# A change to a kernel

A Trainium2 kernel in Tile for eight cores. Each change is traced through the code before it is run; then its result is given, and at the end why.

## The inputs

From the reference program:

~~~python
kernel_name = 'mk_macaron_d1_jaxref_r8_60d043'
_drawn_inputs = setup_float32
def setup_float32(seed: int=0):
    np.random.seed(seed)
    _w = jnp.asarray
    def _L0_attn_setup():
        import jax, jax.numpy as jnp
        import numpy as np
        B, N, DIM = (2, 256, 256)
        HEADS, DIM_HEAD, GQA = (16, 64, 4)
        KV_HEADS = HEADS // GQA
        DIM_INNER = HEADS * DIM_HEAD
        KV_INNER = KV_HEADS * DIM_HEAD
        THETA = 10000.0
        def _rotate_half(t):
            t1, t2 = jnp.split(t, 2, axis=-1)
            return jnp.concatenate([-t2, t1], axis=-1)
        key = jax.random.key(0)
        k1, k2, k3 = jax.random.split(key, 3)
        x = jax.random.normal(k1, (B, N, DIM), dtype=jnp.float32)
        gamma = jnp.ones((DIM,), dtype=jnp.float32)
        w_qkv = jax.random.normal(k2, (DIM, DIM_INNER + 2 * KV_INNER), dtype=jnp.float32) * DIM ** (-0.5)
        w_out = jax.random.normal(k3, (DIM_INNER, DIM), dtype=jnp.float32) * DIM_INNER ** (-0.5)
        return {'x': x, 'gamma': gamma, 'w_qkv': w_qkv, 'w_out': w_out}
    _L0_attn_in = _L0_attn_setup()
    def _L0_ffn_setup():
        import jax, jax.numpy as jnp
        import numpy as np
        DIM_IN = 256
        DIM_HIDDEN = 1024
        key = jax.random.key(0)
        k_x, k_g, k_u, k_d = jax.random.split(key, 4)
        s_in = 1.0 / np.sqrt(DIM_IN)
        s_hid = 1.0 / np.sqrt(DIM_HIDDEN)
        x = jax.random.normal(k_x, (4, 256, DIM_IN), dtype=jnp.float32)
        w_gate = jax.random.uniform(k_g, (DIM_HIDDEN, DIM_IN), jnp.float32, -s_in, s_in)
        w_up = jax.random.uniform(k_u, (DIM_HIDDEN, DIM_IN), jnp.float32, -s_in, s_in)
        w_down = jax.random.uniform(k_d, (DIM_IN, DIM_HIDDEN), jnp.float32, -s_hid, s_hid)
        return {'x': x, 'w_gate': w_gate, 'w_up': w_up, 'w_down': w_down}
    _L0_ffn_in = _L0_ffn_setup()
    _d = {'L0_attn_x': _L0_attn_in['x'], 'L0_attn_gamma': _L0_attn_in['gamma'], 'L0_attn_w_qkv': _L0_attn_in['w_qkv'], 'L0_attn_w_out': _L0_attn_in['w_out'], 'L0_ffn_w_gate': _L0_ffn_in['w_gate'], 'L0_ffn_w_up': _L0_ffn_in['w_up'], 'L0_ffn_w_down': _L0_ffn_in['w_down']}
    _x0 = _d['L0_attn_x']
    _d['L0_attn_x'] = jax.random.normal(jax.random.fold_in(jax.random.key(0), 1), (8, 256, 256), dtype=_x0.dtype)
    del _x0
    return _d
def setup_float32(seed=0):
    import zlib
    import numpy as np
    out = dict(_drawn_inputs(seed))
    spreads = {'L0_attn_gamma': (1.0, 0.2)}
    factors = {}
    for name, (base, spread) in spreads.items():
        noise = np.random.default_rng([zlib.crc32(name.encode()), seed]).standard_normal(out[name].shape)
        drawn = base * np.exp(spread * noise) if base else spread * noise
        out[name] = jnp.asarray(drawn.astype(out[name].dtype))
    for name, factor in factors.items():
        out[name] = (out[name] * factor).astype(out[name].dtype)
    return out
def setup_inputs():
    return {k: jnp.asarray(v).astype(jnp.bfloat16) for k, v in setup_float32(0).items()}
~~~

## The kernel

This version passes the check below.

~~~python
import itertools
import ml_dtypes
import numpy as np
from concourse import mybir
from concourse.libnrt import (
    PhysicalAddress,
    get_dma_mask_from_physical,
    logical_to_physical_core_id,
)
from concourse.masks import make_identity
BF = mybir.dt.bfloat16
F32 = mybir.dt.float32
ALU = mybir.AluOpType
ACT = mybir.ActivationFunctionType
ORDER = (
    "warm.PE.0 fill.PE bn10.V fill.PE fill.PE fill.PE bn11.V Tu.PE.1 fill.PE ag10.V fill.PE "
    "ag11.V fill.PE ve10.V fill.PE eTu.V fill.PE pw10.P Twg0a.PE.2 ve11.V bu.P Twg0b.PE pw11.P "
    "xn10.V T10.PE.3 ewg0.V Td.PE.4 eT10.A Twg1a.PE.5 eTd.A Twg1b.PE xn11.V gf00.PE.6 bd.P "
    "ewg1.V T11.PE.7 uf00.PE.1 sgf00.A gf01.PE.3 eT11.A hf00.V uf01.PE.2 sgf01.A gf10.PE.4 "
    "hf01.V dn10a.PE.0 sgf10.A uf10.PE.5 dn10b.PE wrk.P hf10.V gf11.PE.6 bn20.V uf11.PE.7 "
    "sgf11.A ag20.V xg20.V pw20.P dn11a.PE.1 tbE.A hf11.V rh20.P T20.PE.3 rf20.P rb20.PE.2 "
    "eT20.V dn11b.PE cs0.V x10.A q00.PE.4 bn21.V k0.PE.5 ag21.V eq00.A xg21.V pw21.P q01.PE.6 "
    "ek0.A qc00.V rh21.P T21.PE.7 qs00.P rb21.PE.3 x11.A v0.PE.2 eT21.V eq01.A t20.V q10.PE.0 "
    "t10.V ev0.A qs01.P cs1.V q11.PE.4 eq10.A ks0.V k1.PE.5 kc0.V eq11.A qc01.V rf21.P v1.PE.1 "
    "qc10.V qs10.P ek1.A S000.PE.76 qc11.V ev1.A qs11.V S010.PE.23 t11.V x000.A t21.V S100.PE.04 "
    "x020.A m00.P kc1.V S110.PE.51 ks1.V x010.A m02.V av00.PE.7 x030.A S101.PE.26 m01.P rc00.V "
    "x130.A on00.V av02.PE.3 m03.V x120.A ot00.PE.7 av01.PE.1 rc02.V eo00.V x101.A on02.V "
    "av03.PE.5 pj00.PE.7 x111.A rc03.V rc01.V m10.P S111.PE.32 on03.V x100.A on01.V m11.P "
    "ot03.PE.6 x110.A ot01.PE.5 av10.PE.1 eo03.V x121.A eo01.V ot02.PE.0 av11.PE.4 rc10.V eo02.V "
    "pj01.PE x131.A on10.V m12.P pj02.PE rc11.V tbS.A ot10.PE.6 on11.V pj03.PE m13.P av12.PE.5 "
    "eo10.V bn30.V ot11.PE.3 av13.PE.0 rc12.V ag30.V pj10.PE.1 on12.V x20.A eo11.A ve30.V rc13.V "
    "ot12.PE.2 xm30.V pw30.P pj11.PE on13.V eo12.A T30.PE.4 flag1.V rb30.PE.6 ot13.PE.7 et30.A "
    "pj12.PE eo13.V flagm.PE.5 eT30.V pj13.PE flag2.V gs00.PE.3 bn31.V gs01.PE.2 ag31.V x21.A "
    "ve31.V sgs00.A pw31.P xm31.V us00.PE.0 sgs01.A us01.PE.4 hs00.V T31.PE.7 rb31.PE.6 hs01.V "
    "et31.A dn30a.PE.5 eT31.V dn30b.PE yo0.V "
)
TAIL = (
    "gs10.PE.1 us10.PE.3 sgs10.A gs11.PE.2 hs10.V ubs11.PE.0 sgs11.A uas11.PE.7 dn31p.PE.4 "
    "has11.V hbs11.V dn31q.PE dn31r.PE yo1.V "
)
def input_shard_spec():
    eight = ("core_a", "core_b", "hbm")
    return {
        "L0_attn_x": (eight, None, None),
        "L0_ffn_w_up": (eight, None),
        "L0_ffn_w_down": (None, eight),
    }
def _consts():
    inv = 10000.0 ** (-(np.arange(0, 64, 2, dtype=np.float32) / 64))
    fr = inv[np.arange(128) % 32][:, None] * np.arange(256, dtype=np.float32)[None, :]
    mask = (np.arange(128)[:, None] <= np.arange(128)[None, :]).astype(np.float32)
    return np.concatenate([np.cos(fr), np.sin(fr), mask], axis=1).astype(ml_dtypes.bfloat16)
def kernel(tc, ins, outs):
    nc = tc.nc
    x_d = ins["L0_attn_x"]
    out = outs[0]
    cst_d = nc.inline_tensor(_consts(), name="rope_consts")
    S2 = range(2)
    with (
        tc.sbuf_pool(name="w", bufs=1) as wp,
        tc.psum_pool(name="ps", bufs=1) as pp,
    ):
        def sb(shape, name, dt=BF):
            return wp.tile(shape, dt, name=name)
        def sb2(shape, name, dt=BF):
            return [sb(shape, f"{name}{s}", dt) for s in S2]
        banks = []
        turn = itertools.cycle(range(8))
        def bank(shape, name, dt=F32):
            k = banks.pop(0) if banks else next(turn)
            return pp.tile(shape, dt, name=name, tag=f"b{k}", bufs=1)
        xin = sb([128, 2, 256], "xin")
        wg = sb([128, 8, 256], "wg")
        wu = sb([128, 256], "wu")
        wd = sb([128, 2, 128], "wd")
        uT = sb([128, 2, 128], "uT")
        dT = sb([128, 256], "dT")
        wqkv = sb([128, 2, 1536], "wqkv")
        wo = sb([128, 8, 256], "wo")
        cst = sb([128, 640], "cst")
        gam = sb([128, 256], "gam")
        wgT = sb([128, 2, 1024], "wgT")
        wuT = sb([128, 8, 256], "wuT")
        wdT = sb([128, 8, 256], "wdT")
        wrk = sb([128, 2, 4, 64], "wrk")
        ident = sb([128, 128], "ident")
        ident2 = sb([128, 128], "ident2")
        mhalf = sb([128, 1], "mhalf", F32)
        V = sb([128, 2, 4, 65], "V")
        warm = sb([128, 512], "warm")
        trig2 = cst[:, 0:512].rearrange("p (k t) -> p k t", k=2)
        mask = cst[:, 512:640]
        RMAX = (4 * 1e-5 / 2.56e26) ** -0.5
        wg_d = ins["L0_ffn_w_gate"][:, :].rearrange("(t p) d -> p t d", p=128)
        wo_d = ins["L0_attn_w_out"][:, :].rearrange("(i s kv d) c -> s i d kv c", i=2, s=2, kv=4, d=64)
        gam_d = ins["L0_attn_gamma"][:].unsqueeze(0).to_broadcast([128, 256])
        wqkv_d = ins["L0_attn_w_qkv"][:, :].rearrange("(c p) h -> p c h", p=128)
        nc.sync.dma_start(out=xin[:], in_=x_d[0].rearrange("(s p) d -> p s d", p=128))
        nc.scalar.dma_start(out=wu[:], in_=ins["L0_ffn_w_up"][:, :])
        nc.sync.dma_start(out=wg[:, 0:4, :], in_=wg_d[:, 0:4, :])
        nc.sync.dma_start(out=wg[:, 4:8, :], in_=wg_d[:, 4:8, :])
        nc.sync.dma_start(
            out=wd[:], in_=ins["L0_ffn_w_down"][:, :].rearrange("(c p) h -> p c h", p=128)
        )
        nc.sync.dma_start(out=gam[:], in_=gam_d)
        nc.scalar.preload_act_table(ACT.Silu)
        def later_loads(after):
            loads = [
                nc.sync.dma_start(out=wqkv[:, :, 1024:1536], in_=wqkv_d[:, :, 1024:1536]),
                nc.sync.dma_start(out=cst[:], in_=cst_d[:, :]),
                nc.sync.dma_start(out=wqkv[:, :, 0:1024], in_=wqkv_d[:, :, 0:1024]),
            ]
            for s in S2:
                for i in S2:
                    loads.append(nc.sync.dma_start(
                        out=wo[s * 64 : s * 64 + 64, :, :].rearrange("d (kv i) c -> i d kv c", i=2)[i],
                        in_=wo_d[s, i],
                    ))
            for ld in loads:
                tc.add_manual_dep(
                    ld.ins, after.ins.name,
                    mybir.DependencyInfo(mybir.DependencyClass.Sync, mybir.DependencyReason.DATA),
                    reason="behind the broadcasts")
        NEAR, FAR = range(1, 4), range(4, 8)
        gat = [[sb([128, len(g), 256], f"gat{s}{k}") for k, g in enumerate((NEAR, FAR))] for s in S2]
        landing = [wuT[:], wdT[:]] + [g[:] for p in gat for g in p]
        yo = sb2([128, 256], "yo")
        x1 = sb2([128, 256], "x1")
        x2 = sb2([128, 256], "x2", F32)
        xT1 = sb2([128, 2, 128], "xT1")
        xT2 = sb2([128, 2, 128], "xT2")
        xT3 = sb2([128, 2, 128], "xT3")
        xTc = sb2([128, 2, 128], "xTc")
        rw = sb2([128, 1], "rw", F32)
        rh = {f"{n}{s}": sb([128, 1], f"rh{n}{s}") for n in "23" for s in S2}
        csr = sb2([128, 2, 128], "csr")
        h1 = sb2([128, 8, 128], "h1")
        h2 = sb2([128, 8, 128], "h2")
        qb = sb2([128, 8, 128], "qb")
        kb = sb2([128, 4, 128], "kb")
        qc = sb2([128, 8, 128], "qc")
        qs = sb2([128, 8, 128], "qs")
        kc = sb2([128, 2, 128], "kc")
        ks = sb2([128, 2, 128], "ks")
        t1 = sb2([128, 4, 128], "t1")
        t2 = sb2([128, 4, 128], "t2")
        oT = sb2([128, 8, 128], "oT")
        stt = {f"{n}{s}": sb([128, 6], f"st{n}{s}", F32) for n in "123" for s in S2}
        mvt = {f"{n}{s}": sb([128, 2], f"mv{n}{s}", F32) for n in "123" for s in S2}
        vet = {f"{n}{s}": sb([128, 1], f"ve{n}{s}", F32) for n in "123" for s in S2}
        rst = {f"{n}{s}": sb([128, 1], f"rs{n}{s}", F32) for n in "123" for s in S2}
        xnt = {f"{n}{s}": sb([128, 256], f"xn{n}{s}") for n in "123" for s in S2}
        B = {}
        Pt = {}
        on = {}
        rcall = sb([128, 2, 16], "rcall", F32)
        def copy(e, dst, src):
            return (nc.vector.tensor_copy if e == "V" else nc.scalar.copy)(dst, src)
        def mul(o, a, b, e="V"):
            (nc.gpsimd if e == "P" else nc.vector).tensor_tensor(out=o, in0=a, in1=b, op=ALU.mult)
        def trig(t, s, n):
            return csr[s][:, t, :].unsqueeze(1).to_broadcast([128, n, 128])
        STEP = {}
        SPLIT = ("s11",)
        def step(name, fn):
            STEP[name] = fn
        def f_warm(e):
            B["warm"] = w = bank([128, 512], "warmps")
            for _ in range(4):
                nc.tensor.matmul(w[:], lhsT=warm[:, 0:128], rhs=warm[:], start=True, stop=True)
        step("warm", f_warm)
        step("fill", lambda e: nc.tensor.matmul(
            B["warm"][:, 0:128], lhsT=warm[:, 0:128], rhs=warm[:, 0:128], start=True, stop=True))
        def mk_share(k, src, own, every, sem):
            def tr(e):
                B["T" + k] = tp = bank([128, 256], "T" + k, BF)
                for c in S2:
                    nc.tensor.transpose(tp[:, c * 128 : c * 128 + 128], src[c], ident[:])
            def ev(e):
                i = copy(e, own, B["T" + k][:])
                if k == "d":
                    later_loads(i)
            def send(e):
                inc = cc.remote_dma_broadcast_einops(
                    every[:], own, remote_sem=cc.sems[sem], repeat="R p f -> S p R f")
                cc.wait_inc(cc.sems[sem], inc, acquire=[every[:]])
            step("T" + k, tr)
            step("eT" + k, ev)
            step("b" + k, send)
        mk_share("u", [wu[:, 0:128], wu[:, 128:256]], uT[:].rearrange("p c q -> p (c q)"), wuT, 4)
        mk_share("d", [wd[:, 0, :], wd[:, 1, :]], dT[:], wdT, 5)
        def ln_src(n, s):
            return xin[:, s, :] if n == "1" else B[f"y{1 if n == '2' else 2}{s}"][:]
        def mk_ln(n, s):
            i = f"{n}{s}"
            src = lambda: ln_src(n, s)
            st, mv, ve, rs, xn = stt[i], mvt[i], vet[i], rst[i], xnt[i]
            dst = {"1": xT1, "2": xT2, "3": xTc}[n][s]
            step("bn" + i, lambda e: nc.vector.bn_stats(out=st[:], in_=src()))
            step("ag" + i, lambda e: nc.vector.bn_aggr(out=mv[:], in_=st[:]))
            if n != "2":
                step("ve" + i, lambda e: nc.vector.tensor_scalar_add(ve[:], mv[:, 1:2], 1e-5))
            if n == "1":
                step("xn" + i, lambda e: nc.vector.tensor_scalar(
                    out=xn[:], in0=src(), scalar1=mv[:, 0:1], scalar2=rs[:, 0:1],
                    op0=ALU.subtract, op1=ALU.mult))
            if n == "2":
                step("xg" + i, lambda e: nc.vector.scalar_tensor_tensor(
                    out=xn[:], in0=src(), scalar=mv[:, 0:1], in1=gam[:],
                    op0=ALU.subtract, op1=ALU.mult))
                step("rf" + i, lambda e: nc.gpsimd.tensor_scalar_min(rs[:], rw[s][:], RMAX))
                step("rh" + i, lambda e: nc.gpsimd.tensor_scalar_min(rh[i][:], rw[s][:], RMAX))
            if n == "3":
                step("xm" + i, lambda e: nc.vector.tensor_scalar(
                    out=xn[:], in0=x2[s][:], scalar1=mv[:, 0:1], scalar2=None, op0=ALU.subtract))
            pw_out = {"1": lambda: rs, "2": lambda: rw[s], "3": lambda: rh[i]}[n]()
            pw_in = mv[:, 1:2] if n == "2" else ve[:]
            step("pw" + i, lambda e: nc.gpsimd.tensor_tensor(
                out=pw_out[:], in0=pw_in, in1=mhalf[:], op=ALU.pow))
            def tr(e):
                B["T" + i] = tp = bank([128, 2, 128], "T" + i, BF)
                for c in S2:
                    nc.tensor.transpose(tp[:, c, :], xn[:, c * 128 : c * 128 + 128], ident[:])
            def rb(e):
                B["rb" + i] = bank([128, 128], "rb" + i)
                nc.tensor.matmul(
                    B["rb" + i][:], lhsT=rh[i][:, 0:1].to_broadcast([128, 128]), rhs=ident[:],
                    start=True, stop=True)
            step("T" + i, tr)
            step(("et" if n == "3" else "eT") + i, lambda e: copy(e, dst[:], B["T" + i][:]))
            if n != "1":
                step("rb" + i, rb)
            if n == "2":
                step(f"cs{s}", lambda e: nc.vector.tensor_tensor(
                    out=csr[s][:], in0=trig2[:, :, s * 128 : s * 128 + 128],
                    in1=B["rb" + i][:].unsqueeze(1).to_broadcast([128, 2, 128]), op=ALU.mult))
            if n == "3":
                step("eT" + i, lambda e: nc.vector.tensor_tensor(
                    out=xT3[s][:], in0=xTc[s][:], in1=B["rb" + i][:].unsqueeze(1).to_broadcast([128, 2, 128]),
                    op=ALU.mult))
        for n in "123":
            for s in S2:
                mk_ln(n, s)
        def mk_wgu(k, w, wT, half):
            i = f"w{k}{half}"
            def tr(tiles):
                def f(e):
                    if tiles[0] == 0:
                        B[i] = bank([128, 2, 4, 128], i, BF)
                    for c in S2:
                        for t in tiles:
                            nc.tensor.transpose(
                                B[i][:, c, t, :], w[:, half * 4 + t, c * 128 : c * 128 + 128], ident[:])
                return f
            step("T" + i + "a", tr((0, 1)))
            step("T" + i + "b", tr((2, 3)))
            step("e" + i, lambda e: copy(
                e, wT[:, :, half * 512 : half * 512 + 512],
                B[i][:].rearrange("p c t q -> p c (t q)")))
        for half in S2:
            mk_wgu("g", wg, wgT, half)
        w_g = lambda t, c: wgT[:, c, t * 128 : t * 128 + 128]
        w_u = lambda t, c: wuT[:, t, c * 128 : c * 128 + 128]
        def mk_up(nm, s, xT, h, j):
            i = f"{nm}{s}{j}"
            sg = sb([128, 4, 128], "sg" + i)
            def proj(k, w, a0, n):
                def f(e):
                    B[k + i] = p = bank([128, n, 128], k + i)
                    for a in range(n):
                        t = j * 4 + a0 + a
                        for c in S2:
                            nc.tensor.matmul(
                                p[:, a, :], lhsT=w(t, c), rhs=xT[:, c, :],
                                start=(c == 0), stop=(c == 1))
                return f
            def prod(k, a0, n):
                return lambda e: mul(
                    h[:, j * 4 + a0 : j * 4 + a0 + n, :], B[k + i][:], sg[:, a0 : a0 + n, :])
            step("g" + i, proj("g", w_g, 0, 4))
            step("sg" + i, lambda e: nc.scalar.activation(out=sg[:], in_=B["g" + i][:], func=ACT.Silu))
            if i in SPLIT:
                for k, a0 in (("ua", 0), ("ub", 2)):
                    step(k + i, proj(k, w_u, a0, 2))
                    step("h" + k[1] + i, prod(k, a0, 2))
            else:
                step("u" + i, proj("u", w_u, 0, 4))
                step("h" + i, prod("u", 0, 4))
        for s in S2:
            for j in S2:
                mk_up("f", s, xT1[s], h1[s], j)
                mk_up("s", s, xT3[s], h2[s], j)
        def down(y, h, half, first):
            for t in range(half * 4, half * 4 + 4):
                nc.tensor.matmul(y, lhsT=h[:, t, :], rhs=wdT[:, t, :], start=(first and t == 0), stop=(t == 7))
        def mk_down(s):
            def a1(e):
                B[f"y1{s}"] = bank([128, 256], f"y1{s}")
                y = B[f"y1{s}"][:]
                nc.tensor.matmul(y, lhsT=ident2[:], rhs=xin[:, s, :], start=True, stop=False)
                down(y, h1[s], 0, False)
            def a3(e):
                B[f"y3{s}"] = bank([128, 256], f"y3{s}")
                down(B[f"y3{s}"][:], h2[s], 0, True)
            def part(tiles):
                def f(e):
                    if tiles[0] == 0:
                        B["y31"] = bank([128, 256], "y31")
                    for t in tiles:
                        nc.tensor.matmul(
                            B["y31"][:], lhsT=h2[1][:, t, :], rhs=wdT[:, t, :], start=(t == 0), stop=(t == 7))
                return f
            if s == 1:
                for k, tiles in (("p", (0, 1, 2, 3)), ("q", (4, 5)), ("r", (6, 7))):
                    step("dn31" + k, part(tiles))
            step(f"dn1{s}a", a1)
            step(f"dn1{s}b", lambda e: down(B[f"y1{s}"][:], h1[s], 1, False))
            if s == 0:
                step("dn30a", a3)
                step("dn30b", lambda e: down(B["y30"][:], h2[0], 1, True))
            step(f"yo{s}", lambda e: nc.vector.scalar_tensor_tensor(
                out=yo[s][:], in0=B[f"y3{s}"][:], scalar=0.5, in1=x2[s][:], op0=ALU.mult, op1=ALU.add))
            step(f"x1{s}", lambda e: nc.scalar.activation(
                out=x1[s][:], in_=B[f"y1{s}"][:], func=ACT.Copy, scale=0.5))
            step(f"x2{s}", lambda e: nc.scalar.copy(x2[s][:], B[f"y2{s}"][:]))
        def f_wrk(e):
            for c in S2:
                wk = wqkv[:, c, 1024:1280].rearrange("p (v h d) -> p v h d", v=4, h=2)
                wr = wrk[:, c, :, :].rearrange("p v (h d) -> p v h d", h=2)
                nc.gpsimd.tensor_scalar_mul(wr[:, :, 0, :], wk[:, :, 1, :], -1.0)
                nc.gpsimd.tensor_copy(wr[:, :, 1, :], wk[:, :, 0, :])
        step("wrk", f_wrk)
        def mk_qkv(s):
            def k_(e):
                B[f"k{s}"] = kp = bank([128, 4, 128], f"kp{s}")
                for i in range(4):
                    for c in S2:
                        if i < 2:
                            w = wqkv[:, c, 1024 + i * 128 : 1024 + i * 128 + 128]
                        else:
                            w = wrk[:, c, 2 * (i - 2) : 2 * (i - 2) + 2, :]
                        nc.tensor.matmul(
                            kp[:, i, :], lhsT=w, rhs=xT2[s][:, c, :], start=(c == 0), stop=(c == 1))
            def q_(hf):
                def f(e):
                    B[f"q{s}{hf}"] = qp = bank([128, 4, 128], f"qp{s}{hf}")
                    for i in range(4):
                        t = hf * 4 + i
                        for c in S2:
                            nc.tensor.matmul(
                                qp[:, i, :], lhsT=wqkv[:, c, t * 128 : t * 128 + 128],
                                rhs=xT2[s][:, c, :], start=(c == 0), stop=(c == 1))
                return f
            def v_(e):
                B[f"v{s}"] = vp = bank([128, 4, 64], f"vp{s}")
                for c in S2:
                    nc.tensor.matmul(
                        vp[:], lhsT=xT2[s][:, c, :], rhs=wqkv[:, c, 1280:1536],
                        start=(c == 0), stop=(c == 1))
            step(f"k{s}", k_)
            step(f"ek{s}", lambda e: copy(e, kb[s][:], B[f"k{s}"][:]))
            step(f"t1{s}", lambda e: mul(t1[s][:], kb[s][:], trig(0, s, 4)))
            step(f"t2{s}", lambda e: mul(t2[s][:], kb[s][:], trig(1, s, 4)))
            step(f"kc{s}", lambda e: nc.vector.tensor_tensor(
                out=kc[s][:], in0=t1[s][:, 0:2, :], in1=t2[s][:, 2:4, :], op=ALU.add))
            step(f"ks{s}", lambda e: nc.vector.tensor_tensor(
                out=ks[s][:], in0=t2[s][:, 0:2, :], in1=t1[s][:, 2:4, :], op=ALU.subtract))
            step(f"v{s}", v_)
            def ev(e):
                o, i_, sc = V[:, s, :, 0:64], B[f"v{s}"][:], rst[f"2{s}"][:, 0:1]
                if e == "V":
                    nc.vector.tensor_scalar_mul(o, i_, sc)
                else:
                    nc.scalar.activation(out=o, in_=i_, func=ACT.Copy, scale=sc)
            step(f"ev{s}", ev)
            for hf in S2:
                sl = slice(hf * 4, hf * 4 + 4)
                step(f"q{s}{hf}", q_(hf))
                step(f"eq{s}{hf}", lambda e, hf=hf, sl=sl: copy(e, qb[s][:, sl, :], B[f"q{s}{hf}"][:]))
                step(f"qc{s}{hf}", lambda e, sl=sl: mul(qc[s][:, sl, :], qb[s][:, sl, :], trig(0, s, 4), e))
                step(f"qs{s}{hf}", lambda e, sl=sl: mul(qs[s][:, sl, :], qb[s][:, sl, :], trig(1, s, 4), e))
        def STEP_score(s, u, kt, row_max=None):
                i = f"{s}{u}{kt}"
                sp = [bank([128, 4, 128], f"S{i}{r}") for r in S2]
                for n, (kk, qq) in enumerate(((kc, qc), (ks, qs))):
                    for r in S2:
                        rows = slice(r * 64, r * 64 + 64)
                        nc.tensor.matmul(
                            sp[r][:], lhsT=kk[kt][rows, u, :], rhs=qq[s][rows, u::2, :],
                            start=(n == 0), stop=(n == 1 and row_max is None))
                for r in S2:
                    B[f"S{s}{2 * u + r}{kt}"] = sp[r]
                    if row_max is not None:
                        nc.tensor.matmul(
                            sp[r][:], lhsT=ones[0:16, :], rhs=row_max(2 * u + r), start=False, stop=True)
        def mk_score(s, u, kt):
            step(f"S{s}{u}{kt}", lambda e: STEP_score(s, u, kt))
        def mk_exp(s, kv, kt):
            i = f"{s}{kv}{kt}"
            p = Pt[s, kv, kt] = sb([128, 4, 128], "P" + i)
            step("x" + i, lambda e: nc.scalar.activation(
                out=p[:], in_=B["S" + i][:], func=ACT.Exp, scale=0.125))
            def m(e):
                if e == "P":
                    nc.gpsimd.affine_select(
                        out=p[:], in_=p[:], pattern=[[0, 4], [1, 128]], compare_op=ALU.is_ge,
                        fill=0.0, base=0, channel_multiplier=-1)
                else:
                    mul(p[:], p[:], mask.unsqueeze(1).to_broadcast([128, 4, 128]))
            if kt == s:
                step(f"m{s}{kv}", m)
        def mk_av(s, kv):
            i = f"{s}{kv}"
            rc = rcall[:, s, 4 * kv : 4 * kv + 4].unsqueeze(2)
            o = on[s, kv] = sb([128, 4, 64], "on" + i)
            def av(e):
                B["av" + i] = a = bank([128, 4, 65], "av" + i)
                for j in range(4):
                    for kt in range(s + 1):
                        nc.tensor.matmul(
                            a[:, j, :], lhsT=Pt[s, kv, kt][:, j, :], rhs=V[:, kt, kv, :],
                            start=(kt == 0), stop=(kt == s))
            def ot(e):
                B["ot" + i] = tp = bank([128, 2, 128], "ot" + i, BF)
                for j in S2:
                    nc.tensor.transpose(tp[:, j, :], o[:, 2 * j : 2 * j + 2, :], ident[:])
            def pj(e):
                if kv == 0:
                    B[f"y2{s}"] = bank([128, 256], f"y2{s}")
                y = B[f"y2{s}"][:]
                if kv == 0:
                    nc.tensor.matmul(y, lhsT=ident[:], rhs=x1[s][:], start=True, stop=False)
                for t in (2 * kv, 2 * kv + 1):
                    nc.tensor.matmul(y, lhsT=oT[s][:, t, :], rhs=wo[:, t, :], start=False, stop=(t == 7))
            step("av" + i, av)
            step("rc" + i, lambda e: nc.vector.reciprocal(rc, B["av" + i][:, :, 64:65]))
            step("on" + i, lambda e: mul(o[:], B["av" + i][:, :, 0:64], rc.to_broadcast([128, 4, 64])))
            step("ot" + i, ot)
            step("eo" + i, lambda e: copy(e, oT[s][:, 2 * kv : 2 * kv + 2, :], B["ot" + i][:]))
            step("pj" + i, pj)
        for s in S2:
            mk_down(s)
            mk_qkv(s)
            for kt in range(s + 1):
                for u in S2:
                    mk_score(s, u, kt)
                for kv in range(4):
                    mk_exp(s, kv, kt)
            for kv in range(4):
                mk_av(s, kv)
        step("tbE", lambda e: nc.scalar.preload_act_table(ACT.Exp))
        step("tbS", lambda e: nc.scalar.preload_act_table(ACT.Silu))
        ones = sb([128, 128], "ones")
        fl1 = sb([128, 32], "fl1", F32)
        fl2 = sb([128, 32], "fl2")
        good = sb([1, 1], "good", mybir.dt.int32)
        def f_flag1(e):
            r = rcall[:].rearrange("p s h -> p (s h)")
            nc.vector.tensor_scalar(out=fl1[:], in0=r, scalar1=1e-25, scalar2=None, op0=ALU.is_ge)
            nc.vector.scalar_tensor_tensor(
                out=fl2[:], in0=r, scalar=1e25, in1=fl1[:], op0=ALU.is_le, op1=ALU.mult)
        def f_flagm(e):
            B["flag"] = bank([128, 32], "flag")
            nc.tensor.matmul(B["flag"][:], lhsT=ones[:], rhs=fl2[:], start=True, stop=True)
        def f_flag2(e):
            with nc.allow_low_precision("exact small counts"):
                nc.vector.tensor_reduce(out=good[:], in_=B["flag"][0:1, :], axis=mybir.AxisListType.X, op=ALU.add)
        step("flag1", f_flag1)
        step("flagm", f_flagm)
        step("flag2", f_flag2)
        def fallback():
            negm = sb([128, 128], "negm")
            nc.gpsimd.memset(negm[:], 0.0)
            nc.gpsimd.affine_select(
                out=negm[:], in_=negm[:], pattern=[[-1, 128]], compare_op=ALU.is_ge,
                fill=-3.0e38, base=0, channel_multiplier=1)
            mx = sb([128, 2, 2, 16], "mx", F32)
            mneg = sb([128, 2, 16], "mneg")
            mT = sb([16, 2, 128], "mT")
            mdiag = sb([16, 2, 16, 128], "mdiag")
            for s in S2:
                for kv in range(4):
                    u, r = kv // 2, kv % 2
                    rows = slice(r * 64, r * 64 + 64)
                    for kt in range(s + 1):
                        sp = bank([128, 4, 128], f"N{s}{kv}{kt}")
                        for i in range(4):
                            for n, (kk, qq) in enumerate(((kc, qc), (ks, qs))):
                                nc.tensor.matmul(
                                    sp[:, i, :], lhsT=qq[s][rows, 2 * i + u, :], rhs=kk[kt][rows, u, :],
                                    start=(n == 0), stop=(n == 1))
                        src = sp
                        if kt == s:
                            src = sb([128, 4, 128], f"msk{s}{kv}", F32)
                            nc.vector.tensor_tensor(
                                out=src[:], in0=sp[:], in1=negm[:].unsqueeze(1).to_broadcast([128, 4, 128]),
                                op=ALU.add)
                        nc.vector.tensor_reduce(
                            out=mx[:, s, kt, 4 * kv : 4 * kv + 4], in_=src[:],
                            axis=mybir.AxisListType.X, op=ALU.max)
                if s == 1:
                    nc.vector.tensor_tensor(out=mx[:, 1, 0, :], in0=mx[:, 1, 0, :], in1=mx[:, 1, 1, :], op=ALU.max)
                nc.vector.tensor_scalar_mul(mneg[:, s, :], mx[:, s, 0, :], -1.0)
                tp = bank([16, 128], f"mTp{s}", BF)
                nc.tensor.transpose(tp[:], mneg[:, s, :], ident[:])
                nc.vector.tensor_copy(mT[:, s, :], tp[:])
                mul(mdiag[:, s, :, :], mT[:, s, :].unsqueeze(1).to_broadcast([16, 16, 128]),
                    ident[0:16, 0:16].unsqueeze(2).to_broadcast([16, 16, 128]))
            for s in S2:
                for kt in range(s + 1):
                    for u in S2:
                        STEP_score(s, u, kt, lambda kv: mdiag[:, s, 4 * kv : 4 * kv + 4, :])
                        for kv in (2 * u, 2 * u + 1):
                            STEP[f"x{s}{kv}{kt}"]("A")
                            if kt == s:
                                STEP[f"m{s}{kv}"]("P")
                for kv in range(4):
                    for n, e in (("av", "PE"), ("rc", "V"), ("on", "V"), ("ot", "PE"), ("eo", "V"), ("pj", "PE")):
                        STEP[f"{n}{s}{kv}"](e)
                for n, e in (("bn3", "V"), ("x2", "A"), ("ag3", "V"), ("ve3", "V"), ("pw3", "P"),
                             ("xm3", "V"), ("T3", "PE"), ("et3", "V"), ("rb3", "PE"), ("eT3", "V")):
                    STEP[f"{n}{s}"](e)
            nc.scalar.preload_act_table(ACT.Silu)
            for j in S2:
                for n, e in (("gs", "PE"), ("us", "PE"), ("sgs", "A"), ("hs", "V")):
                    STEP[f"{n}0{j}"](e)
            STEP["dn30a"]("PE")
            STEP["dn30b"]("PE")
            redo = sb([128, 256], "redo")
            nc.vector.scalar_tensor_tensor(
                out=redo[:], in0=B["y30"][:], scalar=0.5, in1=x2[0][:], op0=ALU.mult, op1=ALU.add)
            nc.gpsimd.tensor_copy(yo[0][:], redo[:])
        def run(order):
            for item in order.split():
                name, e, given = (item + ".").split(".")[:3]
                banks[:] = map(int, given)
                STEP[name](e)
            banks.clear()
        def guarded_tail():
            v = nc.values_load(good[0:1, 0:1], min_val=0, max_val=8192)
            with tc.If(v == 128 * 32) as ok:
                run(TAIL)
            with ok.Else():
                fallback()
                run(TAIL)
        with tc.collective(replica_groups=[list(range(8))], shared_outs=landing, sems=6) as cc:
            with tc.manual_schedule(
                engines={
                    mybir.EngineType.PE,
                    mybir.EngineType.Activation,
                    mybir.EngineType.DVE,
                    mybir.EngineType.Pool,
                }
            ):
                nc.vector.memset(warm[:], 0.0)
                make_identity(nc, ident[:])
                nc.gpsimd.memset(ident2[:], 0.0)
                nc.gpsimd.affine_select(
                    out=ident2[:], in_=ident2[:], compare_op=ALU.not_equal, fill=2.0, base=0,
                    pattern=[[-1, 128]], channel_multiplier=1)
                nc.gpsimd.memset(mhalf[:], -0.5)
                nc.gpsimd.memset(ones[:], 1.0)
                nc.gpsimd.memset(V[:, :, :, 64:65], 1.0)
                run(ORDER)
                guarded_tail()
            for arm in tc.SwitchCoreId([mybir.EngineType.Pool, mybir.EngineType.SP, mybir.EngineType.Activation], n=128):
                rank = arm.logical % 8
                root = arm.logical - rank
                phys = lambda lg: logical_to_physical_core_id(lg, arm.node_id_4, trn_type="TRN2")
                if rank:
                    dst = phys(root)
                    pa = PhysicalAddress.from_phys(dst, node_id=arm.node_id_4)
                    k = rank >= 4
                    for s in S2:
                        cc.remote_dma(
                            gat[s][k][:, rank - (4 if k else 1), :], yo[s][:], remote_sem=cc.sems[2 * s + k],
                            pid=pa.pnc, routing_id=pa.rid,
                            dma_engine_mask=get_dma_mask_from_physical(arm.pa.phys, dst),
                        )
                else:
                    cc.wait_entry_barrier(synchronizes=[g[:] for p in gat for g in p])
                    for s in S2:
                        rows = slice(s * 128, s * 128 + 128)
                        nc.scalar.dma_start(out=out[0, rows, :], in_=yo[s][:])
                        for k, g in enumerate((NEAR, FAR)):
                            inc = sum(
                                bin(get_dma_mask_from_physical(phys(root + r), phys(root))).count("1") for r in g
                            )
                            cc.wait_inc(cc.sems[2 * s + k], inc, acquire=[gat[s][k][:]])
                            nc.sync.dma_start(
                                out=out[g[0] : g[-1] + 1, rows, :].rearrange("b p d -> p b d"), in_=gat[s][k][:]
                            )
~~~

## The check

Each version is built for the chip and then run in the instruction-level simulator with its race detector on. The run must end, and the outputs must be finite and agree with the reference within bounds. A version can fail by a data race, a semaphore race, a deadlock, NaN or inf, wrong values, a read of memory that it has not written, or a refusal by the build. The simulator fills memory that was never written with NaN and refuses most reads of bytes that still belong to an earlier tile. Tile gives a tile its slot at its first write; tiles of one tag take their slots in the order in which the code first writes them, while other ready work may be reordered; a deadlock over slots is found when the kernel is built.

## Change 1, to the kernel above

~~~diff
--- before.py
+++ after.py
@@ -13,29 +13,29 @@
 ALU = mybir.AluOpType
 ACT = mybir.ActivationFunctionType
 ORDER = (
-    "warm.PE.0 fill.PE bn10.V fill.PE fill.PE fill.PE bn11.V Tu.PE.1 fill.PE ag10.V fill.PE "
-    "ag11.V fill.PE ve10.V fill.PE eTu.V fill.PE pw10.P Twg0a.PE.2 ve11.V bu.P Twg0b.PE pw11.P "
-    "xn10.V T10.PE.3 ewg0.V Td.PE.4 eT10.A Twg1a.PE.5 eTd.A Twg1b.PE xn11.V gf00.PE.6 bd.P "
-    "ewg1.V T11.PE.7 uf00.PE.1 sgf00.A gf01.PE.3 eT11.A hf00.V uf01.PE.2 sgf01.A gf10.PE.4 "
-    "hf01.V dn10a.PE.0 sgf10.A uf10.PE.5 dn10b.PE wrk.P hf10.V gf11.PE.6 bn20.V uf11.PE.7 "
-    "sgf11.A ag20.V xg20.V pw20.P dn11a.PE.1 tbE.A hf11.V rh20.P T20.PE.3 rf20.P rb20.PE.2 "
-    "eT20.V dn11b.PE cs0.V x10.A q00.PE.4 bn21.V k0.PE.5 ag21.V eq00.A xg21.V pw21.P q01.PE.6 "
-    "ek0.A qc00.V rh21.P T21.PE.7 qs00.P rb21.PE.3 x11.A v0.PE.2 eT21.V eq01.A t20.V q10.PE.0 "
-    "t10.V ev0.A qs01.P cs1.V q11.PE.4 eq10.A ks0.V k1.PE.5 kc0.V eq11.A qc01.V rf21.P v1.PE.1 "
-    "qc10.V qs10.P ek1.A S000.PE.76 qc11.V ev1.A qs11.V S010.PE.23 t11.V x000.A t21.V S100.PE.04 "
-    "x020.A m00.P kc1.V S110.PE.51 ks1.V x010.A m02.V av00.PE.7 x030.A S101.PE.26 m01.P rc00.V "
-    "x130.A on00.V av02.PE.3 m03.V x120.A ot00.PE.7 av01.PE.1 rc02.V eo00.V x101.A on02.V "
-    "av03.PE.5 pj00.PE.7 x111.A rc03.V rc01.V m10.P S111.PE.32 on03.V x100.A on01.V m11.P "
-    "ot03.PE.6 x110.A ot01.PE.5 av10.PE.1 eo03.V x121.A eo01.V ot02.PE.0 av11.PE.4 rc10.V eo02.V "
-    "pj01.PE x131.A on10.V m12.P pj02.PE rc11.V tbS.A ot10.PE.6 on11.V pj03.PE m13.P av12.PE.5 "
-    "eo10.V bn30.V ot11.PE.3 av13.PE.0 rc12.V ag30.V pj10.PE.1 on12.V x20.A eo11.A ve30.V rc13.V "
-    "ot12.PE.2 xm30.V pw30.P pj11.PE on13.V eo12.A T30.PE.4 flag1.V rb30.PE.6 ot13.PE.7 et30.A "
-    "pj12.PE eo13.V flagm.PE.5 eT30.V pj13.PE flag2.V gs00.PE.3 bn31.V gs01.PE.2 ag31.V x21.A "
-    "ve31.V sgs00.A pw31.P xm31.V us00.PE.0 sgs01.A us01.PE.4 hs00.V T31.PE.7 rb31.PE.6 hs01.V "
-    "et31.A dn30a.PE.5 eT31.V dn30b.PE yo0.V "
+    "warm.PE.0 fill.PE bn10.V ra1.PE.1 ra0.PE.2 bn11.V Tu.PE.3 fill.PE ag10.V fill.PE ag11.V "
+    "ve10.V fill.PE fill.PE ve11.V eTu.V pw10.P Twg0a.PE.4 bu.P Twg0b.PE pw11.P xn10.V T10.PE.5 "
+    "ewg0.V Td.PE.6 eT10.A Twg1a.PE.7 eTd.A Twg1b.PE xn11.V gf00.PE.3 bd.P ewg1.V T11.PE.5 "
+    "uf00.PE.4 sgf00.A gf01.PE.6 eT11.A hf00.V uf01.PE.0 sgf01.A gf10.PE.7 hf01.V dn10a.PE "
+    "sgf10.A uf10.PE.3 dn10b.PE hf10.V wrk.P gf11.PE.5 bn20.V uf11.PE.4 sgf11.A ag20.V xg20.V "
+    "dn11a.PE pw20.P tbE.A hf11.V T20.PE.6 rh20.P rf20.P eT20.V rb20.PE.0 dn11b.PE cs0.V x10.A "
+    "q00.PE.7 bn21.V k0.PE.3 ag21.V eq00.A xg21.V pw21.P v0.PE.5 ek0.A rp0.PE.4 qs00.V T21.PE.6 "
+    "rf21.P q01.PE.0 rh21.P x11.A eT21.V qc00.P t20.V ev0.A q11.PE.2 t10.V eq01.A q10.PE.7 ks0.V "
+    "eq11.A kc0.V qc01.P qs01.V rb21.PE.3 k1.PE.6 eq10.A cs1.V S000.PE.15 ek1.A qs11.V qc11.P "
+    "qs10.V S010.PE.02 x010.A t21.V v1.PE.3 t11.V x000.A qc10.P m01.V S110.PE.76 x030.A kc1.V "
+    "ks1.V av01.PE.5 x020.A ev1.V S111.PE.12 m03.P rc01.V x130.A on01.V S101.PE.30 m00.P m02.V "
+    "x120.A ot01.PE.5 x131.A av00.PE.6 av03.PE.7 eo01.V x111.A rc00.V m13.V S100.PE.25 x101.A "
+    "rc03.V on00.V m11.P av02.PE.0 on03.V x121.A ot00.PE.6 av13.PE.3 m10.P rc02.V eo00.V x110.A "
+    "ot03.PE.7 on02.V pj01.PE m12.P pj00.PE eo03.A rc13.V ot02.PE.1 on13.V x100.A av11.PE.6 "
+    "eo02.V pj03.PE tbS.A rc11.V pj02.PE on11.V av10.PE.5 bn30.V ot13.PE.0 ot11.PE.7 rc10.V "
+    "rp1.PE.3 ag30.V av12.PE.2 on10.V x20.A ve30.V eo11.A rc12.V ot10.PE.1 xm30.V pw30.P eo13.A "
+    "on12.V pj11.PE eo10.A T30.PE.6 flag1.V rb30.PE.5 ot12.PE.4 pj10.PE et30.V eo12.A flagm.PE.7 "
+    "pj13.PE eT30.V pj12.PE flag2.V gs00.PE.0 bn31.V gs01.PE.2 ag31.V x21.A ve31.V sgs00.A "
+    "us00.PE.1 pw31.P xm31.V sgs01.A us01.PE.6 hs00.V rb31.PE.4 T31.PE.5 hs01.V et31.A "
+    "dn30a.PE.7 eT31.V dn30b.PE yo0.V "
 )
 TAIL = (
-    "gs10.PE.1 us10.PE.3 sgs10.A gs11.PE.2 hs10.V ubs11.PE.0 sgs11.A uas11.PE.7 dn31p.PE.4 "
+    "gs10.PE.3 us10.PE.0 sgs10.A gs11.PE.2 hs10.V uas11.PE.1 sgs11.A ubs11.PE.5 dn31p.PE.6 "
     "has11.V hbs11.V dn31q.PE dn31r.PE yo1.V "
 )
 def input_shard_spec():
@@ -294,11 +294,6 @@
             for t in range(half * 4, half * 4 + 4):
                 nc.tensor.matmul(y, lhsT=h[:, t, :], rhs=wdT[:, t, :], start=(first and t == 0), stop=(t == 7))
         def mk_down(s):
-            def a1(e):
-                B[f"y1{s}"] = bank([128, 256], f"y1{s}")
-                y = B[f"y1{s}"][:]
-                nc.tensor.matmul(y, lhsT=ident2[:], rhs=xin[:, s, :], start=True, stop=False)
-                down(y, h1[s], 0, False)
             def a3(e):
                 B[f"y3{s}"] = bank([128, 256], f"y3{s}")
                 down(B[f"y3{s}"][:], h2[s], 0, True)
@@ -313,7 +308,7 @@
             if s == 1:
                 for k, tiles in (("p", (0, 1, 2, 3)), ("q", (4, 5)), ("r", (6, 7))):
                     step("dn31" + k, part(tiles))
-            step(f"dn1{s}a", a1)
+            step(f"dn1{s}a", lambda e: down(B[f"y1{s}"][:], h1[s], 0, False))
             step(f"dn1{s}b", lambda e: down(B[f"y1{s}"][:], h1[s], 1, False))
             if s == 0:
                 step("dn30a", a3)
@@ -345,7 +340,7 @@
                 def f(e):
                     B[f"q{s}{hf}"] = qp = bank([128, 4, 128], f"qp{s}{hf}")
                     for i in range(4):
-                        t = hf * 4 + i
+                        t = 2 * i + hf
                         for c in S2:
                             nc.tensor.matmul(
                                 qp[:, i, :], lhsT=wqkv[:, c, t * 128 : t * 128 + 128],
@@ -386,7 +381,7 @@
                     for r in S2:
                         rows = slice(r * 64, r * 64 + 64)
                         nc.tensor.matmul(
-                            sp[r][:], lhsT=kk[kt][rows, u, :], rhs=qq[s][rows, u::2, :],
+                            sp[r][:], lhsT=kk[kt][rows, u, :], rhs=qq[s][rows, 4 * u : 4 * u + 4, :],
                             start=(n == 0), stop=(n == 1 and row_max is None))
                 for r in S2:
                     B[f"S{s}{2 * u + r}{kt}"] = sp[r]
@@ -409,6 +404,16 @@
                     mul(p[:], p[:], mask.unsqueeze(1).to_broadcast([128, 4, 128]))
             if kt == s:
                 step(f"m{s}{kv}", m)
+        done = [0, 0]
+        def mk_resid(s):
+            def r1(e):
+                B[f"y1{s}"] = y = bank([128, 256], f"y1{s}")
+                nc.tensor.matmul(y[:], lhsT=ident2[:], rhs=xin[:, s, :], start=True, stop=False)
+            def r2(e):
+                B[f"y2{s}"] = y = bank([128, 256], f"y2{s}")
+                nc.tensor.matmul(y[:], lhsT=ident[:], rhs=x1[s][:], start=True, stop=False)
+            step(f"ra{s}", r1)
+            step(f"rp{s}", r2)
         def mk_av(s, kv):
             i = f"{s}{kv}"
             rc = rcall[:, s, 4 * kv : 4 * kv + 4].unsqueeze(2)
@@ -425,13 +430,11 @@
                 for j in S2:
                     nc.tensor.transpose(tp[:, j, :], o[:, 2 * j : 2 * j + 2, :], ident[:])
             def pj(e):
-                if kv == 0:
-                    B[f"y2{s}"] = bank([128, 256], f"y2{s}")
-                y = B[f"y2{s}"][:]
-                if kv == 0:
-                    nc.tensor.matmul(y, lhsT=ident[:], rhs=x1[s][:], start=True, stop=False)
+                done[s] += 1
                 for t in (2 * kv, 2 * kv + 1):
-                    nc.tensor.matmul(y, lhsT=oT[s][:, t, :], rhs=wo[:, t, :], start=False, stop=(t == 7))
+                    nc.tensor.matmul(
+                        B[f"y2{s}"][:], lhsT=oT[s][:, t, :], rhs=wo[:, t, :],
+                        start=False, stop=(done[s] % 4 == 0 and t % 2 == 1))
             step("av" + i, av)
             step("rc" + i, lambda e: nc.vector.reciprocal(rc, B["av" + i][:, :, 64:65]))
             step("on" + i, lambda e: mul(o[:], B["av" + i][:, :, 0:64], rc.to_broadcast([128, 4, 64])))
@@ -440,6 +443,7 @@
             step("pj" + i, pj)
         for s in S2:
             mk_down(s)
+            mk_resid(s)
             mk_qkv(s)
             for kt in range(s + 1):
                 for u in S2:
@@ -487,7 +491,7 @@
                         for i in range(4):
                             for n, (kk, qq) in enumerate(((kc, qc), (ks, qs))):
                                 nc.tensor.matmul(
-                                    sp[:, i, :], lhsT=qq[s][rows, 2 * i + u, :], rhs=kk[kt][rows, u, :],
+                                    sp[:, i, :], lhsT=qq[s][rows, 4 * u + i, :], rhs=kk[kt][rows, u, :],
                                     start=(n == 0), stop=(n == 1))
                         src = sp
                         if kt == s:
@@ -516,6 +520,8 @@
                                 STEP[f"m{s}{kv}"]("P")
                 for kv in range(4):
                     for n, e in (("av", "PE"), ("rc", "V"), ("on", "V"), ("ot", "PE"), ("eo", "V"), ("pj", "PE")):
+                        if n == "pj" and kv == 0:
+                            STEP[f"rp{s}"]("PE")
                         STEP[f"{n}{s}{kv}"](e)
                 for n, e in (("bn3", "V"), ("x2", "A"), ("ag3", "V"), ("ve3", "V"), ("pw3", "P"),
                              ("xm3", "V"), ("T3", "PE"), ("et3", "V"), ("rb3", "PE"), ("eT3", "V")):
~~~

### Trace

1. The diff in order:
   - `ORDER` and `TAIL`: new step order, new PSUM bank digits b0..b7, and some engines changed (`ev1.V`, `m13.V`, `m01.V`, `et30.V`, `eo03.A`).
   - `mk_down`: `a1` is gone, and `dn1{s}a` is now only `down(..., False)`.
   - `q_`: weight tile `t = 2 * i + hf`.
   - `STEP_score`: rhs `4 * u : 4 * u + 4`.
   - `mk_resid`: new steps `ra{s}` (tile y1) and `rp{s}` (tile y2), plus the counter `done`.
   - `pj`: no allocation, and stop is taken from `done`.
   - fallback: `4 * u + i`, and an `rp{s}` call before the first `pj`.

2. Is the head order kept? Slot hf*4+i of `qb` used to hold tile hf*4+i, and scores read u, u+2, u+4, u+6. Now slot 4*hf+i holds tile 2i+hf, and scores read slots 4u..4u+3, which are tiles u, 2+u, 4+u, 6+u. For u=1 both forms give 1, 3, 5, 7. The fallback's old 2i+u becomes slot 4u+i, the same tile. `qc`/`qs` multiply by a table that does not depend on the slot. `Pt[:, j]`, `on`, `oT` and `wo` see unchanged heads. The rhs shape stays [64,4,128].

3. Does a score now need fewer q halves, and are they ready? S000 reads half 0 of s=0: `qc00.P` and `qs00.V`-or-P are both earlier (`qs00.P`, `qc00.P`). S010 reads half 1: `qc01.P qs01.V` are earlier. S110 and S111 read `qc11`, `qs11`, both printed before S110. S101 and S100 read `qc10`, `qs10`, both before S101. `kc1`, `ks1` precede S111. All are written before they are read.

4. y1: `ra1.PE.1 ra0.PE.2` open the groups with start=True, stop=False in b1 and b2. `ident2` is filled on Pool before `run(ORDER)`, and `xin` comes by DMA; Tile orders both. `dn10a`, `dn10b` add to B["y10"], and t=7 stops it. A second start in that bank would clear the written bits, as the Trainium skill's PSUM page says. Does any step use b1 or b2 meanwhile? The next b2 is `q11.PE.2` and the next b1 is `S000.PE.15`. Readers of y10 are bn20, xg20, x10, all before q11; readers of y11 are bn21, xg21, x11, all before S000. The groups stay whole.

5. Slot cycles: none can form if no new tile on PE precedes, in the text, a reader or a later write of the old tile of its bank. First stretch:
   - b3: Tu (eTu) → gf00 (sgf00) → uf10 (hf10) → k0 (ek0) → rb21 (cs1) → v1 (ev1) → S101.
   - b4: Twg0 (ewg0) → uf00 (hf00) → uf11 (hf11) → rp0.
   - b5: T10 (eT10) → T11 (eT11) → gf11 (sgf11) → v0 (ev0) → S000's second.
   - b6: Td (eTd) → gf01 (sgf01) → T20 (eT20) → T21 (eT21) → k1 (ek1) → S110's second.
   - b7: Twg1 (ewg1) → gf10 (sgf10) → q00 (eq00) → q10 (eq10) → S110's first.
   - b0: warm, last fill before `uf01.PE.0` → uf01 (hf01) → rb20 (cs0) → q01 (eq01) → S010.

   Each bracketed reader stands before the successor.

6. Attention stretch:
   - b5: kv1 score (x010) → av01 (rc01, on01) → ot01 (eo01) → S100's second (x110) → av10 (rc10, on10) → rb30 (eT30) → T31.
   - b1: S000 (x000) → S111's first (x121) → ot02 (eo02) → ot10 (eo10) → us00.
   - b2: S010's second (x030) → S111's second (x131) → S100's first (x100) → av12 (rc12, on12) → gs01.
   - b0: x020 → S101's second (x111) → av02 (rc02, on02) → ot13 (eo13) → gs00.
   - b6: x130 → av00 (on00) → ot00 (eo00) → av11 (on11) → T30 (et30) → us01.
   - b7: x120 → av03 (on03) → ot03 (eo03) → ot11 (eo11) → flagm (flag2) → dn30a.
   - b3: x101 → av13 (rc13, on13) → rp1 (bn31, x21) → gs10.
   - b4: y20 from rp0 to bn30, x20 → ot12 (eo12) → rb31.

   No inversion exists, so no slot cycle.

7. TAIL: us10 b0 after sgs00; gs11 b2 after sgs01; uas11 b1 after hs00; ubs11 b5 after et31; dn31p b6 after hs01. `uas11` precedes `has11`, and `ubs11` precedes `hbs11`. dn31p reads h2 tiles 0..3, written by hs10. Closed.

8. y2: `rp0` reads x1[0], and `x10.A` is earlier; `rp1` follows `x11.A`. Order for s=0 is pj01, pj00, pj03, pj02; `done` runs 1..4, so stop falls at the second tile of pj02. Each follows its own `eo`: eo01, eo00, eo03, eo02. bn30 follows pj02. For s=1 the order is pj11, pj10, pj13, pj12, with eo11, eo10, eo13, eo12 earlier; bn31 follows pj12. In the fallback `done` goes 5..8, and 8 % 4 == 0 stops at kv=3. There `rp` takes a bank exactly where `pj` kv=0 did. Between that and x2 come six tiles (av, ot for kv 1..3), so y2's bank is not asked for again before it is read.

9. av inputs: av01 after m01; av03 after m03; av00 after m00; av02 after m02; av13 after x130, x131, m13; av11 after x110, x111, m11; av10 after x100, x101, m10; av12 after x120, x121, m12. V slice 0 by ev0, slice 1 by ev1, which follows v1 and `rf21.P`. `flag1` follows all eight `rc` steps.

10. Changed engines. `ev1.V` runs `tensor_scalar_mul(o, i_, sc)`: one PSUM fp32 input, a [128,1] fp32 scalar, SBUF output, all legal for VectorE. `m01.V`, `m13.V` multiply by a 0/1 mask. Could inf times 0 give NaN? Normalised inputs and 0.125 scaling keep exponents small. Every Pool step (`qc`, `qs`, `m`, `pw`, `rh`, `rf`, `wrk`, `bu`, `bd`) has SBUF operands only, so GpSimd never touches PSUM.

11. Remaining orderings: T20 after xg20; rb20 after rh20; cs0 after rb20; k0 after wrk; gf01 after ewg1; gf10 after eT11; uf00 after bu; dn10a after bd and hf00; dn11b after hf11; gs00 after eT30; dn30b after hs01; yo0 last. `tbE` follows sgf11, and `tbS` follows x100, the last exp; sgs00 comes after it. Two readers of one bank, such as bn20 on VectorE and x10 on ScalarE, are tracked by Tile, and text order agrees with every engine's order.

12. Weighing: no fault is found. The riskiest new access is the long-open y1/y2 accumulation, with `dn11a` adding into b1 long after `ra1`. It is closed because b1's next allocation is `S000.PE.15`, after `x11.A`. A second concern, the slot permutation of `qb`, is closed by `t = 2 * i + hf` against `4 * u : 4 * u + 4`. The forecast is a pass.

Verdict before the run: it passes the check (chance of passing: 91 in 100).

### Result

The version passed the check.

## Why change 1 passed

A near version deadlocked:

~~~text
concourse.bass_interp.DeadlockException: Deadlock detected!
Tile ot03_1095 (needed by I-1096, InstMatmult from kernel.py::431) is waiting for a slot of tag 'b2' of pool 'ps' (bufs=1); all of that tag's slots are held by y20_1047.
If the tiles on a line above must be live at the same time, raise bufs= for their tag or give some of them another tag.
Core 0, ins I-1097, InstMatmult from kernel.py::431 deadlocked waiting for instruction I-1096, InstMatmult from kernel.py::431 to start in instruction I-1097
Core 0, ins I-1098, InstTensorCopy from kernel.py::158 deadlocked waiting for instruction I-1096, InstMatmult from kernel.py::431 to complete in instruction I-1098
[cut]
~~~

From that version to this one:

~~~diff
--- before.py
+++ after.py
@@ -519,7 +519,8 @@
                             if kt == s:
                                 STEP[f"m{s}{kv}"]("P")
-                STEP[f"rp{s}"]("PE")
                 for kv in range(4):
                     for n, e in (("av", "PE"), ("rc", "V"), ("on", "V"), ("ot", "PE"), ("eo", "V"), ("pj", "PE")):
+                        if n == "pj" and kv == 0:
+                            STEP[f"rp{s}"]("PE")
                         STEP[f"{n}{s}{kv}"](e)
                 for n, e in (("bn3", "V"), ("x2", "A"), ("ag3", "V"), ("ve3", "V"), ("pw3", "P"),
~~~

The easiest place to break was the fallback's PSUM slots. There `banks` is empty, so `bank` takes `next(turn)` round eight tags, each with `bufs=1`. `y2{s}` must stay live from `rp{s}` until its readers `bn3{s}` and `x2{s}`, both after the last `pj`.

The near version called `STEP[f"rp{s}"]("PE")` before the `kv` loop. ORDER names a bank for every allocation, so the turn starts at b0. Fourteen tiles (twelve `N`, two `mTp`) and four s=0 score tiles bring it to b2 for y20. The av/ot pairs of kv 0 to 3 then take b3, b4, b5, b6, b7, b0, b1 and b2. So ot03 wants b2, as the message says: "held by y20_1047". The slot is freed only after pj03, which needs ot03: a cycle, found in the build.

The line `if n == "pj" and kv == 0:` puts av00 in b2, ot00 in b3 and y20 in b4. Only six tiles follow before the readers, ending with ot03 in b2. T30 takes b3; rb30 takes b4, but stands after `bn3` and `x2`. For s=1 the same spacing holds. The deciding rule comes from the message and the code: one slot per tag, held until the last read or write of its tile, here y20's last reader.

On a chip. No chip run of this version is shown, and a pass in the simulator leaves that open.

The trace in hindsight. The forecast was right. Step 8 decided it: it places `rp` where `pj` kv=0 used to allocate and counts six tiles, av and ot for kv 1 to 3, before y2's readers; the recount gives six. Steps 5 to 7 hold when the bank chains are recounted against ORDER and TAIL. Two details are false, without effect on the forecast: step 3's parenthesis gives `qs00.P` where ORDER has `qs00.V`, and step 10 lists `qs` among the Pool steps although all four `qs` steps in the new ORDER run on VectorE. The other steps hold. The result settles the doubts over slot cycles in the build, in both arms, and over the long-open y1 groups in the simulator. Which arm the run executed is not shown, so the fallback's values are to be taken as not run.

To carry over. When an accumulator's allocation is moved to its own step in code that draws single-slot PSUM tags in rotation, count the tiles allocated between it and its last reader, in the rarely taken branch too: with eight tags, the eighth later tile asks for its slot again.
